# Six layers: linear, cross and causal attention with quantised feed-forwards

A Trainium2 kernel in raw Bass, and a series of changes to it. Each change is traced through the code, then its result is given.

Six layers run in turn, each ending in a layer norm whose batch 0 is applied by ScalarE and batch 1 by VectorE into one of two `X` buffers. TensorE does the projections, score products and transposes into eight PSUM banks, ScalarE does exponentials and copies, VectorE does maxima, residuals and scales, and the Pool engine quantises weights and reduces across partitions. The causal layer loops over 32 heads: `first_pass` writes scores for the row maxima that `head_maxima` takes, and `LEAD` trips later `second_pass` writes transposed scores that ScalarE exponentiates. First passes alternate between banks 0 to 2 and banks 3 to 5 for heads below `LEAD`, then keep to banks 0 to 2, while second passes use banks 3 to 5. Named semaphores such as `s_psum` and `max_ready` order the engines; `step` orders dependent instructions on VectorE itself.

## The inputs

The reference program's inputs, by name, type and shape:

~~~text
x: float32 [2, 512, 128]
ctx_1024: float32 [2, 32, 128]
mask_BxSxS2_bf0: bool [2, 512, 32]
mask_BxS2_bf0: bool [2, 32]
mask_Bx1xSxS2_if1: int32 [2, 1, 512, 32]
L0_attn_qkv_w: float32 [384, 128]
L0_attn_qkv_b: float32 [384]
L0_attn_proj_w: float32 [128, 128]
L0_attn_proj_b: float32 [128]
L0_xattn_Wq: float32 [128, 128]
L0_xattn_bq: float32 [128]
L0_xattn_Wk: float32 [128, 128]
L0_xattn_bk: float32 [128]
L0_xattn_Wv: float32 [128, 128]
L0_xattn_bv: float32 [128]
L0_xattn_Wo: float32 [128, 128]
L0_xattn_bo: float32 [128]
L0_ffn_w1: float32 [512, 128]
L0_ffn_b1: float32 [512]
L0_ffn_w2: float32 [128, 512]
L0_ffn_b2: float32 [128]
L1_attn_Wq: float32 [128, 128]
L1_attn_Wk: float32 [128, 128]
L1_attn_Wv: float32 [128, 128]
L1_attn_Wo: float32 [128, 128]
L1_attn_bo: float32 [128]
L1_xattn_Wv: float32 [128, 128]
L1_xattn_Wk: float32 [128, 128]
L1_xattn_Wq: float32 [128, 128]
L1_xattn_Wo: float32 [128, 128]
L1_xattn_bo: float32 [128]
L1_ffn_W1: float32 [512, 128]
L1_ffn_b1: float32 [512]
L1_ffn_W2: float32 [128, 512]
L1_ffn_b2: float32 [128]
~~~

## The kernel

This version passes the check below. Parts that the changes do not touch are left out, as marked.

~~~python
from contextlib import ExitStack
import numpy as np
import concourse.bass as bass
from concourse import mybir
from concourse.alu_op_type import AluOpType as ALU
F32 = mybir.dt.float32
BF16 = mybir.dt.bfloat16
U8 = mybir.dt.uint8
I32 = mybir.dt.int32
ACT = mybir.ActivationFunctionType
AX = mybir.AxisListType
RMAX = bass.bass_isa.ReduceOp.max
RADD = bass.bass_isa.ReduceOp.add
B, S, D, H, S2, F = 2, 512, 128, 16, 32, 512
HD = D // H
P = 128
NT = B * S // P
TB = S // P
T = B * S
FC = F // P
SCALE = 1.0 / float(np.sqrt(HD))
ATTN = {0: 0, 1: 1, 3: 2, 4: 3}
TILED = {0: 0, 1: 1, 4: 2}
OUT_W = {0: "proj", 1: "xo0", 3: "ao", 4: "xo1"}
LAG = 4
ROUND = 1.5 * 2.0 ** 23
NEG = -1e30
W_AT = {}
# ... lines 29 to 33 left out
W_COLS = _c
C_AT = {"bq": 0, "bk": 1, "xbq": 2, "xbk": 3, "b1": 4}
C_COLS = 4 + FC
R_AT = {}
# ... lines 38 to 41 left out
R_COLS = _c
K_AT = {}
# ... lines 44 to 48 left out
K_COLS = _c
K_FIRST = K_AT["causal"][0]
QKV_W = 3 * D
def constants():
    k = np.zeros((P, K_COLS), np.float32)
    p = np.arange(P)
    def put(name, a):
        k[:, K_AT[name][0]:K_AT[name][1]] = a.reshape(P, -1)
    put("ident", np.eye(P))
    put("headblk", (p[:, None] // HD == p[None, :] // HD))
    put("head16", (p[:, None] // HD == np.arange(H)[None, :]))
    put("pairmask", (p[:, None] // HD % 2 == np.arange(2)[None, :])
        & ((p[:, None] < 16 * PRODUCTS) | ((p[:, None] // 16 == PRODUCTS) & (p[:, None] % HD < 3))))
    put("causal", np.where(p[None, :] > p[:, None], NEG, 0.0))
    put("causalT", np.where(p[:, None] > p[None, :], NEG, 0.0))
    hk = np.arange(H * S2)
    put("blkK", (p[:, None] // HD == hk[None, :] // S2))
    v = np.zeros((P, 4, D + H))
    for j in range(4):
        v[:, j, :D] = (p[None, :] // HD == 4 * j + p[:, None] // S2)
        v[:, j, D:] = (np.arange(H)[None, :] == 4 * j + p[:, None] // S2)
    put("blkV", v)
    put("rep", np.where(p[:, None] < S2, p[:, None] == hk[None, :] % S2, 0.0))
    return k
PRODUCTS = 6
K_STACKS = ((0, 3), (3, 2), (5, 1))
K_READS = len(K_STACKS)
PAIRS = H // 2
ROWS1 = 16 * PRODUCTS
ROWS2 = ROWS1 + 16
COL1 = {3: 0, 2: 512, 0: 896, 1: 1024}
COL2 = {0: 0, 1: 512, 3: 896, 2: 1024}
HEADW = 1280
NH = B * H
QUAD = 4
EW = 32
LEAD = 5
def build(nc, x, xT, wT, cols, rows, consts, ctxT, w1, w2, g1, g2, m0, m1, out):
    ctx = ExitStack()
    with ctx:
        def sb(name, shape, dt=F32):
            return ctx.enter_context(nc.sbuf_tensor(name, shape, dt))
        names = {}
        def sem(name):
            if name not in names:
                names[name] = ctx.enter_context(nc.semaphore(name))
            return names[name]
        ps = ctx.enter_context(nc.psum_tensor("ps", [P, 8, 512], F32))
        bounceQ = nc.dram_tensor("bounceQ", (B, PRODUCTS * P, S), BF16, kind="Internal").ap()
        bounceK = nc.dram_tensor("bounceK", (B, 3 * P, S), BF16, kind="Internal").ap()
        def bank(n):
            return ps[:, n, :]
        W = sb("W", [P, W_COLS])
        C = sb("C", [P, C_COLS])
        R = sb("R", [P, R_COLS])
        K = sb("K", [P, K_COLS])
        XTQ = sb("XTQ", [P, 3 * T])
        XT = [XTQ[:, i * T:(i + 1) * T] for i in range(2)]
        QT = XTQ[:, 2 * T:3 * T]
        PE_ = XTQ[:, 0:2 * HEADW].rearrange("p (a n) -> p a n", a=2)
        X = [sb(f"X{i}", [P, NT, D]) for i in range(2)]
        XB = sb("XB", [P, NT, D])
        RES = sb("RES", [P, NT, D])
# ... lines 112 to 119 left out
        ATT = sb("ATT", [P, NT, D])
        ATTT = sb("ATTT", [P, T])
# ... lines 122 to 126 left out
        HH = sb("HH", [P, FC * T])
        QKV = HH[:, 0:NT * 3 * D].rearrange("p (t c) -> p t c", t=NT)
        KS = HH[:, :].bitcast(BF16).rearrange("p (h n) -> p h n", h=PAIRS)
        scratch = sb("scratch", [P, 3 * T])
        KT, QE, KE = (scratch[:, i * T:(i + 1) * T] for i in range(3))
        SS = scratch[:, 0:T].rearrange("p (a h k) -> p a h k", a=2, h=H)
        PP = scratch[:, T:2 * T].rearrange("p (a n) -> p a n", a=2)
        PT = scratch[:, 2 * T:3 * T].rearrange("p (a n) -> p a n", a=2)
        parts = scratch[:, :].bitcast(BF16).rearrange("p (a c n) -> p a c n", a=2, c=3)
        QC, KC = parts[:, 0], parts[:, 1]
        KUall = [sb(f"KU{u}", [P, PAIRS * T], BF16) for u in range(2)]
        KU = [a[:, :].rearrange("p (h n) -> p h n", h=PAIRS) for a in KUall]
        HQ = KUall[0][:, 0:FC * T]
        XQ = KUall[0][:, 4 * T:5 * T]
        XQT = KUall[0][:, 5 * T:6 * T]
        xqf = KUall[0][:, 6 * T:8 * T].bitcast(F32)
        WNAMES = ("w1n", "w2n", "g1n", "g2n")
        WN = {n: KUall[1][:, 2 * F * i:2 * F * (i + 1)].bitcast(F32) for i, n in enumerate(WNAMES)}
        WQ = {n: KUall[1][:, F * (8 + i):F * (9 + i)] for i, n in enumerate(WNAMES)}
# ... lines 146 to 159 left out
        CT = sb("CT", [P, B * S2])
        CR = sb("CR", [P, B, 4, S2])
        xk = sb("xk", [P, 2, B * S2])
        KB = sb("KB", [P, 2, B, H, S2])
        VB = sb("VB", [P, 2, B, 4, D + H])
# ... lines 165 to 171 left out
        MB = sb("MB", [S2, 2, T], BF16)
# ... lines 173 to 175 left out
        VA = sb("VA", [P, NT, H, EW])
        QS = sb("QS", [P, PAIRS, T], BF16)
        negm = sb("negm", [P, NT, H])
        nrest = sb("nrest", [P, TB, QUAD])
        NS = sb("NS", [P, NT, H, HD], BF16)
        OT = sb("OT", [P, S])
        rz = sb("rz", [P, 2, TB, QUAD])
        WQT = {n: sb(n + "t", [P, F], BF16) for n in WN}
# ... lines 184 to 190 left out
        HQT = sb("HQT", [P, 2, F], BF16)
# ... lines 192 to 199 left out
        def w(name):
            return W[:, W_AT[name][0]:W_AT[name][1]]
        def row(name):
            return R[:, R_AT[name][0]:R_AT[name][1]]
        def k(name):
            return K[:, K_AT[name][0]:K_AT[name][1]]
        def tile(t, n=P):
            return slice(t * n, (t + 1) * n)
        def batch(b):
            return slice(b * TB, (b + 1) * TB)
        def heads(a):
            return a.unsqueeze(2).to_broadcast([P, a.shape[1], HD])
        def split(a, n):
            return a.rearrange("p (a b) -> p a b", b=n)
# ... lines 214 to 258 left out
        def _(pool):
            chain = [0]
            def step(ins):
                chain[0] += 1
                ins.then_inc(sem("pool_step"), 1)
                pool.wait_ge(sem("pool_step"), chain[0])
# ... lines 265 to 270 left out
            pool.wait_ge(sem("consts0_loaded"), 16)
            nc.gpsimd.tensor_copy(identB[:, :], k("ident")).then_inc(sem("identB_ready"), 1)
            pool.wait_ge(sem("ctx_loaded"), 16)
            for b in range(B):
# ... lines 275 to 313 left out
            def integers(n, g, scales, ternary):
                for j in range(scales):
                    sl = slice(j * F // scales, (j + 1) * F // scales)
                    last = nc.gpsimd.tensor_scalar(wtmp[:, sl], WN[g][:, sl], winv[:, n + j:n + j + 1], ROUND, ALU.mult, ALU.add)
                step(last)
                if ternary:
                    step(nc.gpsimd.tensor_scalar(wtmp[:, :], wtmp[:, :], ROUND + 1.0, ROUND - 1.0, ALU.min, ALU.max))
                nc.gpsimd.tensor_scalar(WQ[g][:, :], wtmp[:, :], ROUND, None, ALU.subtract).then_inc(sem(g + "_quantised"), 1)
                pool.wait_ge(sem(g + "_quantised"), 1)
            for n in range(2):
# ... lines 324 to 334 left out
            ln_pool(1)
            pool.wait_ge(sem("xmax_ready"), 1)
            nc.gpsimd.partition_all_reduce(fall[:, 0:1], fs[:, 0:1], P, RMAX).then_inc(sem("xall_ready"), 1)
            pool.wait_ge(sem("hmax_ready"), 1)
            nc.gpsimd.partition_all_reduce(fall[:, 1:2], fs[:, 1:2], P, RMAX).then_inc(sem("hall_ready"), 1)
            for l in range(2, 6):
                ln_pool(l)
        @block.scalar
        def _(act):
            def ln_apply(l):
                act.wait_ge(sem("ln_rstd"), B * l + 1)
                for t in range(TB):
                    last = nc.scalar.activation(X[(l + 1) % 2][:, t, :], RES[:, t, :], ACT.Identity,
                                                bias=nbias[:, t:t + 1], scale=rstd[:, t:t + 1])
                last.then_inc(sem("ln_applied0"), 1)
            def weights_copy(first):
                for n in (first, first + 1):
                    act.wait_ge(sem("wT_psum"), n + 1)
                    nc.scalar.copy(WQT[WNAMES[n]][:, :], bank(n).bitcast(BF16)[:, 0:F]).then_inc(sem("wT_ready"), 1)
            def xt_copy(l, b):
                act.wait_ge(sem("xT_psum"), B * (l - 1) + b + 1)
                nc.scalar.copy(XT[l % 2][:, b * S:(b + 1) * S], bank(4 + b)).then_inc(sem("xT_ready"), 1)
            def att_copy(l, b):
                act.wait_ge(sem("attT_psum"), B * ATTN[l] + b + 1)
                nc.scalar.copy(ATTT[:, b * S:(b + 1) * S], bank(4 + b)).then_inc(sem("attT_ready"), 1)
            def cross(l, n):
                for b in range(B):
                    xt_copy(l, b)
                    act.wait_ge(sem("xq_psum"), B * n + b + 1)
                    nc.scalar.activation(QT[:, b * S:(b + 1) * S], bank(4 + b), ACT.Identity,
                                         bias=C[:, 2:3] if n == 0 else 0.0).then_inc(sem("xq_ready"), 1)
                for t in range(NT):
                    act.wait_ge(sem("xs_shifted"), NT * n + t + 1)
                    if t >= 2:
                        act.wait_ge(sem("xp_transposed"), NT * n + t - 1)
                    nc.scalar.activation(PP[:, t % 2, :], SS[:, t % 2, :, :].rearrange("p h k -> p (h k)"), ACT.Exp,
                                         scale=SCALE).then_inc(sem("xp_ready"), 1)
                    if t == NT - 1:
                        att_copy(l, 0)
                    act.wait_ge(sem("xp_transposed"), NT * n + t + 1)
                    if t >= 2:
                        act.wait_ge(sem("xo_psum"), NT * n + t - 1)
                    nc.scalar.copy(PT[:, t % 2, :], bank(2 + t % 2)).then_inc(sem("xpT_ready"), 1)
                att_copy(l, 1)
                if l == 1:
                    weights_copy(0)
                ln_apply(l)
# ... lines 382 to 392 left out
            for n in range(2):
                act.wait_ge(sem("xk_psum"), 2)
                nc.scalar.activation(xk[:, n, :], ps[:, 7, n * 64:n * 64 + 64], ACT.Identity,
                                     bias=C[:, 3:4] if n == 0 else 0.0).then_inc(sem("xk_ready"), 1)
            act.wait_ge(sem("eps_set"), 1)
            for b in range(B):
# ... lines 399 to 426 left out
            for n in range(LEAD - 1, NH + LEAD + 1):
# ... lines 428 to 436 left out
                if 0 <= c < NH:
# ... lines 438 to 440 left out
                    nc.scalar.activation(PE_[:, c % 2, :], ps[:, 3:6, :].rearrange("p a b -> p (a b)")[:, 0:HEADW],
                                         ACT.Exp, scale=SCALE).then_inc(sem("aexp_ready"), 1)
                if c >= QUAD and c % QUAD == 0:
                    g = c // QUAD - 1
                    act.wait_ge(sem("pv_done"), c)
# ... lines 446 to 458 left out
                    nc.scalar.activation(sl, sl, ACT.Gelu).then_inc(sem("gh_ready"), 1)
                if t >= LAG:
                    u = t - LAG
                    act.wait_ge(sem("ghT_psum"), u + 1)
                    if u >= 2:
                        act.wait_ge(sem("gy_psum"), u - 1)
                    nc.scalar.copy(HQT[:, u % 2, :], bank(4 + u % 2).bitcast(BF16)[:, 0:F]).then_inc(sem("ghT_ready"), 1)
            ln_apply(5)
        @block.vector
        def _(dve):
            chain = [0]
            def step(ins):
                chain[0] += 1
                ins.then_inc(sem("dve_step"), 1)
                dve.wait_ge(sem("dve_step"), chain[0])
            def layer_norm(l, residual):
                for b in range(B):
                    residual(b)
                    for t in range(b * TB, (b + 1) * TB):
                        last = nc.vector.bn_stats(stats[:, t, :], RES[:, t, :])
                    step(last)
                    for t in range(b * TB, (b + 1) * TB):
                        last = nc.vector.bn_aggr(mv[:, t, :], stats[:, t, :])
                    step(last)
                    sl = batch(b)
                    if b == 0:
                        nc.vector.tensor_scalar(nmean[:, sl], mv[:, sl, 0], -1.0, None, ALU.mult)
                    nc.vector.tensor_scalar(varp[:, sl], mv[:, sl, 1], 1e-5, None, ALU.add).then_inc(sem("ln_var"), 1)
                dve.wait_ge(sem("ln_rstd"), B * l + 2)
                for t in range(TB, NT):
                    last = nc.vector.tensor_scalar(X[(l + 1) % 2][:, t, :], RES[:, t, :], mv[:, t, 0:1], rstd[:, t:t + 1],
                                                   ALU.subtract, ALU.mult)
                last.then_inc(sem("ln_applied1"), 1)
            def attn_residual(l, order):
                def residual(b):
                    dve.wait_ge(sem("y_psum"), B * l + b + 1)
                    dve.wait_ge(sem("xb_ready"), B * order + b + 1)
                    step(nc.vector.tensor_tensor(RES[:, batch(b), :], split(bank(4 + b), D), XB[:, batch(b), :], ALU.add))
                return residual
            def cross(l, n):
                for t in range(NT + 3):
                    if t < NT:
                        dve.wait_ge(sem("xs_psum"), NT * n + t + 1)
                        s3 = split(bank(t % 2), S2)
                        step(nc.vector.tensor_reduce(xmax[:, t, :], s3, AX.X, ALU.max))
                        if t >= 2:
                            dve.wait_ge(sem("xp_ready"), NT * n + t - 1)
                        nc.vector.tensor_tensor(SS[:, t % 2, :, :], s3, xmax[:, t, :].unsqueeze(2).to_broadcast([P, H, S2]),
                                                ALU.subtract).then_inc(sem("xs_shifted"), 1)
                    if t >= 3:
                        u = t - 3
                        dve.wait_ge(sem("xo_psum"), NT * n + u + 1)
                        o = bank(6 + u % 2)
                        step(nc.vector.reciprocal(xz[:, u % 2, :], o[:, D:D + H]))
                        if n == 0:
                            step(nc.vector.tensor_scalar(xv[:, u % 2, :], xmax[:, u, :], NEG / 2, None, ALU.is_gt))
                            step(nc.vector.tensor_tensor(xz[:, u % 2, :], xz[:, u % 2, :], xv[:, u % 2, :], ALU.mult))
                        nc.vector.tensor_tensor(split(ATT[:, u, :], HD), split(o[:, 0:D], HD), heads(xz[:, u % 2, :]),
                                                ALU.mult).then_inc(sem("att_ready"), 1)
            def int8_scales(n, by_chunk, at):
                dve.wait_ge(sem(n + "_loaded"), 16)
                c = FC if by_chunk else 1
                step(nc.vector.tensor_reduce(wam[:, at:at + c], split(WN[n][:, :], F // c), AX.X, ALU.max,
                                             apply_absolute_value=True))
                step(nc.vector.tensor_scalar(ws[:, at:at + c], wam[:, at:at + c], 1e-8, 1.0 / 127.0, ALU.max, ALU.mult))
                nc.vector.reciprocal(winv[:, at:at + c], ws[:, at:at + c]).then_inc(sem(n + "_scaled"), 1)
            def ternary_sums():
                for n, g in enumerate(("g1n", "g2n")):
                    dve.wait_ge(sem(g + "_loaded"), 16)
                    nc.vector.tensor_reduce(gsum[:, n:n + 1], WN[g][:, :], AX.X, ALU.add, apply_absolute_value=True
                                            ).then_inc(sem("gabs_ready"), 1)
            def ternary_scales():
                for n, g in enumerate(("g1n", "g2n")):
                    dve.wait_ge(sem("gall_ready"), n + 1)
                    step(nc.vector.tensor_scalar(ws[:, 5 + n:6 + n], gall[:, n:n + 1], 1.0 / (F * D), 1e-5, ALU.mult, ALU.max))
                    nc.vector.reciprocal(winv[:, 5 + n:6 + n], ws[:, 5 + n:6 + n]).then_inc(sem(g + "_scaled"), 1)
            def block_keys():
                dve.wait_ge(sem("consts_loaded"), 16)
                for n in range(2):
                    dve.wait_ge(sem("xk_ready"), n + 1)
                    for b in range(B):
                        last = nc.vector.tensor_tensor(KB[:, n, b, :, :], split(k("blkK"), S2),
                                                       xk[:, n, tile(b, S2)].unsqueeze(1).to_broadcast([P, H, S2]), ALU.mult)
                    last.then_inc(sem("kb_ready"), 1)
# ... lines 543 to 574 left out
            for b in range(B):
                dve.wait_ge(sem("sum_psum"), b + 1)
                for a in range(2):
                    step(nc.vector.tensor_tensor(wcon[:, b, a, :], ps[:, 2 + b, tile(a, H)], k("head16"), ALU.mult))
                    step(nc.vector.tensor_reduce(sums[:, b, a:a + 1], wcon[:, b, a, :], AX.X, ALU.add))
                    step(nc.vector.tensor_scalar(sums[:, b, a:a + 1], sums[:, b, a:a + 1], 1e-6, None, ALU.add))
                    last = nc.vector.tensor_scalar(wcon[:, b, a, :], k("head16"), sums[:, b, a:a + 1], None, ALU.mult)
                    if a == 0:
                        step(last)
# ... lines 584 to 587 left out
            for b in range(B):
                dve.wait_ge(sem("con_psum"), b + 1)
                step(nc.vector.tensor_scalar(alloc_in[:, b, :], ps[:, 2 + b, 0:TB * H], 1e-6, 1.0, ALU.add, ALU.min))
                nc.vector.tensor_scalar(alloc_in[:, b, :], alloc_in[:, b, :], -1.0, None, ALU.max).then_inc(sem("con_clipped"), 1)
            for b in range(B):
                dve.wait_ge(sem("comp_ready"), b + 1)
# ... lines 594 to 596 left out
                last.then_inc(sem("vcomp_ready"), 1)
            int8_scales("w1n", True, 0)
            int8_scales("w2n", False, FC)
            for b in range(B):
                dve.wait_ge(sem("kv_psum"), b + 1)
                nc.vector.tensor_tensor(kvm[:, b, :], ps[:, 4 + b, 0:D], k("headblk"), ALU.mult).then_inc(sem("kvm_ready"), 1)
                step(nc.vector.reciprocal(zr[:, b, :], ps[:, 4 + b, D:D + H]))
                dve.wait_ge(sem("alloc_ready"), b + 1)
                step(nc.vector.scalar_tensor_tensor(fa[:, b, :], fa[:, b, :], float(S), den[:, b, 0, :], ALU.mult, ALU.mult))
                step(nc.vector.tensor_tensor(split(fa[:, b, :], H), split(fa[:, b, :], H),
                                             zr[:, b, :].unsqueeze(1).to_broadcast([P, TB, H]), ALU.mult))
                if b == 0:
                    block_values(1)
            for b in range(B):
                dve.wait_ge(sem("fo_psum"), b + 1)
                nc.vector.tensor_tensor(ATT[:, b * TB:(b + 1) * TB, :].rearrange("p t (h d) -> p (t h) d", d=HD),
                                        split(bank(b), HD), heads(fa[:, b, :]), ALU.mult).then_inc(sem("att_ready"), TB)
            ternary_scales()
            layer_norm(0, attn_residual(0, 0))
            cross(1, 0)
            layer_norm(1, attn_residual(1, 1))
            dve.wait_ge(sem("ln_applied0"), 2)
            dve.wait_ge(sem("ln_applied1"), 2)
            step(nc.vector.tensor_reduce(fs[:, 0:1], X[0][:, :, :], AX.XY, ALU.max))
            nc.vector.tensor_copy(fs[:, 2:3], fs[:, 0:1]).then_inc(sem("xmax_ready"), 1)
            dve.wait_ge(sem("xall_ready"), 1)
            step(nc.vector.tensor_scalar(fs[:, 4:5], fall[:, 0:1], 1e-8, 1.0 / 255.0, ALU.max, ALU.mult))
            step(nc.vector.reciprocal(fs[:, 5:6], fs[:, 4:5]))
            dve.wait_ge(sem("xT_ready"), B * 1 + 2)
            step(nc.vector.tensor_scalar(xqf[:, :], XT[0][:, :], fs[:, 5:6], 0.0, ALU.mult, ALU.max))
            nc.vector.tensor_scalar(XQT[:, :], xqf[:, :], ROUND, ROUND, ALU.add, ALU.subtract).then_inc(sem("xint_ready"), 1)
            step(nc.vector.tensor_scalar(sc1[:, :], ws[:, 0:FC], fs[:, 4:5], None, ALU.mult))
            step(nc.vector.reciprocal(isc1[:, :], sc1[:, :]))
            step(nc.vector.tensor_tensor(bq1[:, :], C[:, 4:4 + FC], isc1[:, :], ALU.mult))
            step(nc.vector.tensor_scalar(bq1[:, :], bq1[:, :], ROUND, ROUND, ALU.add, ALU.subtract))
            nc.vector.tensor_tensor(bq1[:, :], bq1[:, :], sc1[:, :], ALU.mult).then_inc(sem("f1_scales"), 1)
            for n in range(FC * B):
                j, b = n // B, n % B
                dve.wait_ge(sem("fh_ready"), n + 1)
                last = nc.vector.tensor_reduce(hmax[:, n:n + 1], HH[:, j * T + b * S:j * T + (b + 1) * S], AX.X, ALU.max)
            step(last)
            step(nc.vector.tensor_reduce(fs[:, 1:2], hmax[:, :], AX.X, ALU.max))
            nc.vector.tensor_copy(fs[:, 3:4], fs[:, 1:2]).then_inc(sem("hmax_ready"), 1)
            dve.wait_ge(sem("hall_ready"), 1)
            step(nc.vector.tensor_scalar(fs[:, 6:7], fall[:, 1:2], 1e-8, 1.0 / 255.0, ALU.max, ALU.mult))
            step(nc.vector.reciprocal(fs[:, 7:8], fs[:, 6:7]))
            for b in range(B):
                for j in range(FC):
                    sl = slice(j * T + b * S, j * T + (b + 1) * S)
                    last = nc.vector.tensor_scalar(HH[:, sl], HH[:, sl], fs[:, 7:8], ROUND, ALU.mult, ALU.add)
                step(last)
                for j in range(FC):
# ... lines 649 to 651 left out
            dve.wait_ge(sem("srow_psum"), 1)
            step(nc.vector.tensor_scalar(srow[:, :], ps[:, 4, 0:D], fs[:, 6:7], None, ALU.mult))
            step(nc.vector.reciprocal(irow[:, :], srow[:, :]))
            step(nc.vector.tensor_tensor(brow[:, :], row("res2"), irow[:, :], ALU.mult))
# ... lines 656 to 658 left out
            def ffn_residual(b):
                dve.wait_ge(sem("y_psum"), B * 2 + b + 1)
                step(nc.vector.tensor_tensor(RES[:, batch(b), :], split(bank(6 + b), D),
                                             srow[:, :].unsqueeze(1).to_broadcast([P, TB, D]), ALU.mult))
                step(nc.vector.tensor_tensor(RES[:, batch(b), :], RES[:, batch(b), :], XB[:, batch(b), :], ALU.add))
            layer_norm(2, ffn_residual)
            for b in range(B):
                sl = slice(b * S, (b + 1) * S)
                for n, (name, C3) in enumerate((("q", QC), ("k", KC))):
                    dve.wait_ge(sem(f"{name}_high"), b + 1)
                    if b:
                        dve.wait_ge(sem(f"{name}_split"), b)
                    else:
                        dve.wait_ge(sem("ln_applied1"), 3)
                    nc.vector.tensor_tensor(rest[:, n, :], bank(2 * n + b), C3[:, 0, sl], ALU.subtract
                                            ).then_inc(sem(f"{name}_rest"), 1)
                for n, (name, C3) in enumerate((("q", QC), ("k", KC))):
                    dve.wait_ge(sem(f"{name}_middle"), b + 1)
                    dve.wait_ge(sem(f"{name}_rest"), b + 1)
# ... lines 678 to 680 left out
                dve.wait_ge(sem("av_psum"), b + 1)
                nc.vector.tensor_copy(VA[:, b * TB:(b + 1) * TB, :, 0:HD].rearrange("p t h d -> p (t h) d"),
                                      split(bank(6 + b), HD)).then_inc(sem("va_ready"), 1)
            def mask_keys(chunk):
                b, r = chunk // (PAIRS // 2), 2 * (chunk % (PAIRS // 2))
                sl = slice(b * S, (b + 1) * S)
                dve.wait_ge(sem(f"k_stacked{b}"), 16 * K_READS)
                if chunk == 0:
                    dve.wait_ge(sem("ks_ones"), 1)
                for u in range(2):
                    last = nc.vector.tensor_scalar(KU[u][:, r:r + 2, sl], KS[:, r:r + 2, sl], k("pairmask")[:, u:u + 1], None,
                                                   ALU.mult)
                last.then_inc(sem("ku_ready"), 1)
            def head_maxima(n):
                b, h = n // H, n % H
                dve.wait_ge(sem("s_psum"), n + 1)
                at = 3 * (n % 2) if n < LEAD else 0
                flat = ps[:, at:at + 3, :].rearrange("p a b -> p (a b)")
                for i in range(TB):
                    last = nc.vector.tensor_reduce(negm[:, b * TB + i, h:h + 1], flat[:, COL1[i]:COL1[i] + P * (i + 1)],
                                                   AX.X, ALU.max, negate=True)
                last.then_inc(sem("max_ready"), 1)
            def split_maxima(g):
                dve.wait_ge(sem("max_ready"), QUAD * (g + 1))
                b, h = g * QUAD // H, g * QUAD % H
                m = negm[:, b * TB:(b + 1) * TB, h:h + QUAD]
                high, middle, low = (NS[:, b * TB:(b + 1) * TB, h:h + QUAD, c] for c in range(3))
                step(nc.vector.tensor_copy(high, m))
                step(nc.vector.tensor_tensor(nrest[:, :, :], m, high, ALU.subtract))
                step(nc.vector.tensor_copy(middle, nrest[:, :, :]))
                nc.vector.tensor_tensor(low, nrest[:, :, :], middle, ALU.subtract).then_inc(sem("ns_ready"), 1)
            def normalise(g):
                dve.wait_ge(sem("oT_psum"), g + 1)
                b, h = g * QUAD // H, g * QUAD % H
                o = bank(6 + g % 2).rearrange("p (t j e) -> p t j e", t=TB, j=QUAD)
                step(nc.vector.reciprocal(rz[:, g % 2, :, :], o[:, :, :, HD]))
                for t in range(TB):
                    last = nc.vector.tensor_tensor(split(ATT[:, b * TB + t, h * HD:(h + QUAD) * HD], HD), o[:, t, :, 0:HD],
                                                   heads(rz[:, g % 2, t, :]), ALU.mult)
                last.then_inc(sem("quad_ready"), 1)
            dve.wait_ge(sem("ns_cleared"), 1)
            for chunk in range(2):
                mask_keys(chunk)
            for n in range(NH + LEAD + 3):
                if n < NH:
                    head_maxima(n)
                    if n % QUAD == QUAD - 1:
                        split_maxima(n // QUAD)
                    if n % 2 == 0 and 2 + n // 2 < PAIRS:
                        mask_keys(2 + n // 2)
                if n >= LEAD + 2 and (n - LEAD - 2) % QUAD == QUAD - 1:
                    normalise((n - LEAD - 2) // QUAD)
            layer_norm(3, attn_residual(3, 2))
            cross(4, 1)
            layer_norm(4, attn_residual(4, 3))
            dve.wait_ge(sem("ln_applied0"), 5)
            dve.wait_ge(sem("ln_applied1"), 5)
            step(nc.vector.tensor_reduce(tsc[:, 0, :], X[1][:, :, :], AX.X, ALU.max, apply_absolute_value=True))
            step(nc.vector.tensor_scalar(tsc[:, 0, :], tsc[:, 0, :], 1e-5, 1.0 / 127.0, ALU.max, ALU.mult))
            step(nc.vector.reciprocal(tsc[:, 1, :], tsc[:, 0, :]))
            step(nc.vector.tensor_scalar(tsc[:, 0, :], tsc[:, 0, :], ws[:, 5:6], None, ALU.mult))
# ... lines 742 to 765 left out
            def ternary_residual(b):
                dve.wait_ge(sem("gy_psum"), TB * (b + 1))
                dve.wait_ge(sem("xb_ready"), B * 4 + b + 1)
                for t in range(b * TB, (b + 1) * TB):
                    last = nc.vector.scalar_tensor_tensor(RES[:, t, :], ps[:, 6 + b, tile(t % TB)], tsc[:, 2, t:t + 1],
                                                          XB[:, t, :], ALU.mult, ALU.add)
                step(last)
            layer_norm(5, ternary_residual)
        @block.tensor
        def _(pe):
            mm = nc.tensor.matmul
            def project(dst, name, src, b):
                return mm(dst, w(name), src[:, b * S:(b + 1) * S], start=True, stop=True)
            def transpose_att(l, b):
                if l == 3:
                    pe.wait_ge(sem("quad_ready"), H // QUAD * (b + 1))
                else:
                    pe.wait_ge(sem("att_ready"), NT * TILED[l] + TB * (b + 1))
                for i in range(TB):
                    last = nc.tensor.transpose(bank(4 + b)[:, tile(i)], ATT[:, b * TB + i, :], k("ident"))
                last.then_inc(sem("attT_psum"), 1)
            def project_out(l, b):
                pe.wait_ge(sem("attT_ready"), B * ATTN[l] + b + 1)
                for i in range(TB):
                    last = mm(bank(4 + b)[:, tile(i)], ATTT[:, tile(b * TB + i)], w(OUT_W[l]), start=True, stop=True)
                last.then_inc(sem("y_psum"), 1)
            def attention_tail(l):
                for b in range(B):
                    transpose_att(l, b)
                for b in range(B):
                    project_out(l, b)
            def transpose_x(l, b):
                pe.wait_ge(sem(f"ln_applied{b}"), l)
                for i in range(TB):
                    last = nc.tensor.transpose(bank(4 + b)[:, tile(i)], X[l % 2][:, b * TB + i, :], k("ident"))
                last.then_inc(sem("xT_psum"), 1)
            def queries(l, n, b):
                transpose_x(l, b)
                pe.wait_ge(sem("xT_ready"), B * (l - 1) + b + 1)
                project(bank(4 + b), f"xq{n}", XT[l % 2], b).then_inc(sem("xq_psum"), 1)
            def cross(l, n):
                queries(l, n, 0)
                pe.wait_ge(sem("xq_ready"), B * n + 1)
                for t in range(NT + 2):
                    if t < NT:
                        if t >= 2:
                            pe.wait_ge(sem("xs_shifted"), NT * n + t - 1)
                        mm(bank(t % 2), QT[:, tile(t)], KB[:, n, t // TB, :, :].rearrange("p h k -> p (h k)"),
                           start=True, stop=False)
                        mm(bank(t % 2), MB[:, n, tile(t)], repB[:, :], start=False, stop=True).then_inc(sem("xs_psum"), 1)
                    if t == 0:
                        queries(l, n, 1)
                    if t == TB - 1:
                        pe.wait_ge(sem("xq_ready"), B * n + B)
                    if t == NT:
                        transpose_att(l, 0)
                    if 1 <= t <= NT:
                        u = t - 1
                        pe.wait_ge(sem("xp_ready"), NT * n + u + 1)
                        if u >= 2:
                            pe.wait_ge(sem("xpT_ready"), NT * n + u - 1)
                        for j in range(4):
                            last = nc.tensor.transpose(bank(2 + u % 2)[:, tile(j)], PP[:, u % 2, tile(j)], k("ident"))
                        last.then_inc(sem("xp_transposed"), 1)
                    if t == NT:
                        project_out(l, 0)
                    if t >= 2:
                        u = t - 2
                        pe.wait_ge(sem("xpT_ready"), NT * n + u + 1)
                        if u >= 2:
                            pe.wait_ge(sem("att_ready"), NT * TILED[l] + u - 1)
                        for j in range(4):
                            last = mm(bank(6 + u % 2)[:, 0:D + H], PT[:, u % 2, tile(j)], VB[:, n, u // TB, j, :],
                                      start=(j == 0), stop=(j == 3))
                        last.then_inc(sem("xo_psum"), 1)
                transpose_att(l, 1)
                project_out(l, 1)
# ... lines 843 to 848 left out
            for t in range(NT):
                if t >= 4:
                    pe.wait_ge(sem("qkv_biased"), t - 3)
                mm(ps[:, 4 + t % 4, 0:3 * D], XT[0][:, tile(t)], w("qkv"), start=True, stop=True).then_inc(sem("qkv_psum"), 1)
            pe.wait_ge(sem("fqk_ready"), 2)
            for b in range(B):
# ... lines 855 to 863 left out
            for n in range(2):
                mm(ps[:, 7, n * 64:n * 64 + 64], w(f"xk{n}"), CT[:, :], start=True, stop=True).then_inc(sem("xk_psum"), 1)
            pe.wait_ge(sem("ctxrep_ready"), 1)
            for n in range(2):
                for b in range(B):
                    mm(ps[:, 6, tile(2 * n + b)], CR[:, b, :, :].rearrange("p a k -> p (a k)"), w(f"xv{n}"),
                       start=True, stop=True).then_inc(sem("xv_psum"), 1)
            for b in range(B):
                pe.wait_ge(sem("den_ready"), b + 1)
# ... lines 873 to 916 left out
            for n in range(FC * B):
# ... lines 918 to 920 left out
                if n >= 4:
                    pe.wait_ge(sem("fh_ready"), n - 3)
                mm(bank(n % 4), WQT["w1n"][:, tile(j)], XQT[:, b * S:(b + 1) * S], start=True, stop=True).then_inc(sem("fh_psum"), 1)
            mm(ps[:, 4, 0:D], ws[:, FC:FC + 1].to_broadcast([P, P]), k("ident"), start=True, stop=True).then_inc(sem("srow_psum"), 1)
            for b in range(B):
                pe.wait_ge(sem("hq_ready"), b + 1)
                for i in range(TB):
                    t = b * TB + i
                    for j in range(FC):
                        last = mm(bank(6 + b)[:, tile(i)], HQ[:, j * T + t * P:j * T + (t + 1) * P], WQT["w2n"][:, tile(j)],
                                  start=(j == 0), stop=(j == FC - 1))
                last.then_inc(sem("y_psum"), 1)
            for b in range(B):
                transpose_x(3, b)
                pe.wait_ge(sem("xT_ready"), B * 2 + b + 1)
                project(bank(b), "aq", XT[1], b).then_inc(sem("aq_psum"), 1)
                project(bank(2 + b), "ak", XT[1], b).then_inc(sem("ak_psum"), 1)
                for i in range(TB):
                    last = mm(bank(6 + b)[:, tile(i)], XT[1][:, tile(b * TB + i)], w("av"), start=True, stop=True)
                last.then_inc(sem("av_psum"), 1)
            pe.wait_ge(sem("q_rest"), B)
            pe.wait_ge(sem("k_rest"), B)
            pe.wait_ge(sem("va_ready"), B)
            pe.wait_ge(sem("va_ones"), 1)
            pe.wait_ge(sem("causal_ready"), 1)
            def first_pass(n):
                b, h = n // H, n % H
                r, u = h // 2, h % 2
                t0 = b * TB
                if n >= 2:
                    pe.wait_ge(sem("max_ready"), n - 1 if n < LEAD else n)
                at = 3 * (n % 2) if n < LEAD else 0
                flat = ps[:, at:at + 3, :].rearrange("p a b -> p (a b)")
                for i in (3, 2, 0, 1):
                    o = flat[:, COL1[i]:COL1[i] + P * (i + 1)]
                    mm(o, QS[0:ROWS1, r, tile(t0 + i)], KU[u][0:ROWS1, r, t0 * P:(t0 + i + 1) * P], start=True, stop=True)
                    last = mm(o[:, i * P:(i + 1) * P], identB[:, :], causalB[:, :], start=False, stop=True,
                              skip_group_check=True)
                last.then_inc(sem("s_psum"), 1)
            def transpose_maxima(g):
                b, h = g * QUAD // H, g * QUAD % H
                pe.wait_ge(sem("ns_ready"), g + 1)
                if g >= 2:
                    pe.wait_ge(sem("quad_ready"), g - 1)
                for r in range(QUAD // 2):
                    for t in range(TB):
                        last = nc.tensor.transpose(split(bank(6 + g % 2).bitcast(BF16), S)[ROWS1:ROWS2, r, tile(t)],
                                                   NS[:, b * TB + t, h + 2 * r:h + 2 * r + 2, :].rearrange("p u c -> p (u c)"),
                                                   identB[:, :])
                last.then_inc(sem("negm_psum"), 1)
            def second_pass(c):
                b, h = c // H, c % H
                r, u = h // 2, h % 2
                t0 = b * TB
                if c % QUAD == 0:
                    pe.wait_ge(sem("negmT_ready"), c // QUAD + 1)
                if c == 0:
                    pe.wait_ge(sem("max_ready"), LEAD)
                else:
                    pe.wait_ge(sem("aexp_ready"), c)
                flat = ps[:, 3:6, :].rearrange("p a b -> p (a b)")
                for i in (0, 1, 3, 2):
                    o = flat[:, COL2[i]:COL2[i] + P * (TB - i)]
                    q = slice((t0 + i) * P, (t0 + TB) * P)
                    mm(o, KU[u][0:ROWS2, r, tile(t0 + i)], QS[0:ROWS2, r, q], start=True, stop=True)
                    last = mm(o[:, 0:P], identB[:, :], causalTB[:, :], start=False, stop=True, skip_group_check=True)
                last.then_inc(sem("sT_psum"), 1)
            def weigh(c):
                b, h = c // H, c % H
                j = h % QUAD
                pe.wait_ge(sem("aexp_ready"), c + 1)
                for i in range(TB):
                    last = mm(bank(6 + c // QUAD % 2)[EW * j:EW * (j + 1), i * P:S], VA[:, b * TB + i, h, :],
                              PE_[:, c % 2, COL2[i]:COL2[i] + P * (TB - i)], start=(i == 0), stop=(i == TB - 1))
                last.then_inc(sem("pv_done"), 1)
            def transpose_outputs(g):
                pe.wait_ge(sem("o_ready"), g + 1)
                for t in range(TB):
                    last = nc.tensor.transpose(bank(6 + g % 2)[:, tile(t)], OT[:, tile(t)], k("ident"))
                last.then_inc(sem("oT_psum"), 1)
            for n in range(NH + LEAD + 3):
                c = n - LEAD
                if n < NH and n % H == 0:
                    pe.wait_ge(sem(f"q_stacked{n // H}"), 16)
                if n < NH and n % 4 == 0:
                    pe.wait_ge(sem("ku_ready"), n // 4 + 1)
                if c >= -1 and (c + 1) % QUAD == 0 and c + 1 < NH:
                    transpose_maxima((c + 1) // QUAD)
                if n < NH:
# ... lines 1010 to 1023 left out
            for t in range(NT + LAG + 1):
                if t < NT:
                    if t >= 4:
                        pe.wait_ge(sem("gh_biased"), t - 3)
                    mm(bank(t % 4), XQT[:, tile(t)], WQT["g1n"][:, :], start=True, stop=True).then_inc(sem("gh_psum"), 1)
                if LAG <= t < NT + LAG:
                    u = t - LAG
# ... lines 1031 to 1044 left out
def kernel(**inputs):
# ... lines 1046 to 1072 left out
    for name, v in arrays.items():
        v = np.ascontiguousarray(v)
        fed["in_" + name] = v
        aps.append(nc.dram_tensor("in_" + name, v.shape, mybir.dt.from_np(v.dtype), kind="ExternalInput").ap())
    out = nc.dram_tensor("out_0", (B, S, D), F32, kind="ExternalOutput").ap()
# ... lines 1078 to 1081 left out
~~~

## The check

Each version is built for the chip and then run in the instruction-level simulator with its race detector on. The run must end, and the outputs must be finite and agree with the reference within bounds. A version can fail by a data race (a PSUM bank conflict among them), a semaphore race, a deadlock, NaN or inf, wrong values, a read of memory that it has not written, or a refusal by the build. The simulator fills memory that was never written with NaN and refuses most reads of bytes that still belong to an earlier tile.

## Change 1, to the kernel above

~~~diff
--- before.py
+++ after.py
@@ -471,7 +471,7 @@
                 chain[0] += 1
                 ins.then_inc(sem("dve_step"), 1)
                 dve.wait_ge(sem("dve_step"), chain[0])
-            def layer_norm(l, residual):
+            def layer_norm(l, residual, first_batch=None):
                 for b in range(B):
                     residual(b)
                     for t in range(b * TB, (b + 1) * TB):
@@ -484,6 +484,9 @@
                     if b == 0:
                         nc.vector.tensor_scalar(nmean[:, sl], mv[:, sl, 0], -1.0, None, ALU.mult)
                     nc.vector.tensor_scalar(varp[:, sl], mv[:, sl, 1], 1e-5, None, ALU.add).then_inc(sem("ln_var"), 1)
+                if first_batch:
+                    dve.wait_ge(sem("ln_applied0"), l + 1)
+                    first_batch()
                 dve.wait_ge(sem("ln_rstd"), B * l + 2)
                 for t in range(TB, NT):
                     last = nc.vector.tensor_scalar(X[(l + 1) % 2][:, t, :], RES[:, t, :], mv[:, t, 0:1], rstd[:, t:t + 1],
@@ -614,11 +617,11 @@
             ternary_scales()
             layer_norm(0, attn_residual(0, 0))
             cross(1, 0)
-            layer_norm(1, attn_residual(1, 1))
-            dve.wait_ge(sem("ln_applied0"), 2)
+            layer_norm(1, attn_residual(1, 1),
+                       lambda: nc.vector.tensor_reduce(fs[:, 2:3], X[0][:, batch(0), :], AX.XY, ALU.max))
             dve.wait_ge(sem("ln_applied1"), 2)
-            step(nc.vector.tensor_reduce(fs[:, 0:1], X[0][:, :, :], AX.XY, ALU.max))
-            nc.vector.tensor_copy(fs[:, 2:3], fs[:, 0:1]).then_inc(sem("xmax_ready"), 1)
+            step(nc.vector.tensor_reduce(fs[:, 3:4], X[0][:, batch(1), :], AX.XY, ALU.max))
+            nc.vector.tensor_tensor(fs[:, 0:1], fs[:, 2:3], fs[:, 3:4], ALU.max).then_inc(sem("xmax_ready"), 1)
             dve.wait_ge(sem("xall_ready"), 1)
             step(nc.vector.tensor_scalar(fs[:, 4:5], fall[:, 0:1], 1e-8, 1.0 / 255.0, ALU.max, ALU.mult))
             step(nc.vector.reciprocal(fs[:, 5:6], fs[:, 4:5]))
~~~

`layer_norm` gains a `first_batch` callback, and layer 1 uses it to take the maximum of `X[0]` over batch 0 before batch 1 is normalised, combining the two partial maxima afterwards in `fs[:, 0:1]`. Two things are to be checked: whether `ln_applied0` reaches `l + 1` without needing anything VectorE does later, and whether `fs[:, 2:3]` and `fs[:, 3:4]` are both complete when the `tensor_tensor` reads them.

`ln_apply(1)` on ScalarE writes tiles 0 to 3 of `X[0]` and adds the second count to `ln_applied0`, so `l + 1` is 2. It waits for `ln_rstd` at 3. VectorE has issued both `ln_var` increments of the layer before the new wait, and its own next wait already asks `ln_rstd` for 4. Ahead of `ln_apply(1)`, `att_copy(1, 1)` rests on 16 `att_ready` counts, 8 from layer 0 and 8 from `cross(1, 0)`. `weights_copy(0)` concerns `w1n` and `w2n`, scaled by `int8_scales` much earlier. The chain uses only VectorE work that precedes the wait.

The reduce into `fs[:, 2:3]` carries no `step`. Four `tensor_scalar` instructions follow, the last raising `ln_applied1` to 2, and VectorE waits for that. The Trainium skill's PSUM page calls VectorE's queue strict FIFO, and its page "VectorE: DVE Perf Modes" reports that a single intervening VectorE op already removes a stale read of an earlier op's result. The reduce into `fs[:, 3:4]` comes next, under `step`.

Both halves are therefore complete when the `tensor_tensor` reads them, and its `xmax_ready` releases the Pool engine's read of `fs[:, 0:1]`.

Verdict: it passes the check.

Result: the version passed the check.

## Change 2, to the kernel above

~~~diff
--- before.py
+++ after.py
@@ -975,7 +975,7 @@
                 if c % QUAD == 0:
                     pe.wait_ge(sem("negmT_ready"), c // QUAD + 1)
                 if c == 0:
-                    pe.wait_ge(sem("max_ready"), LEAD)
+                    pe.wait_ge(sem("max_ready"), TB * LEAD)
                 else:
                     pe.wait_ge(sem("aexp_ready"), c)
                 flat = ps[:, 3:6, :].rearrange("p a b -> p (a b)")
~~~

The wait on `max_ready` that precedes the first `second_pass` is raised from `LEAD` to `TB * LEAD`. Two things are to be checked: whether `head_maxima` can raise `max_ready` to that count from the `first_pass` calls that TensorE issues before this wait, and whether the wait covers every read of banks 3 to 5 by `head_maxima` before `second_pass(0)` writes them.

`head_maxima` ends with `last.then_inc(sem("max_ready"), 1)`, one count per head, and `first_pass` likewise adds one to `s_psum` per head. `TB * LEAD` is 4 × 5 = 20, so the wait asks for the maxima of heads 0 to 19. With `c = n - LEAD`, `second_pass(0)` belongs to TensorE's trip `n = 5`, when only heads 0 to 5 have had their first pass.

TensorE therefore stops with `s_psum` at 6. VectorE finishes `head_maxima(5)`, bringing `max_ready` to 6, and enters `head_maxima(6)`, where `dve.wait_ge(sem("s_psum"), n + 1)` needs 7. The seventh count comes from `first_pass(6)`, which lies behind TensorE's wait in its own stream. TensorE needs 14 more heads from VectorE, and VectorE needs the next head from TensorE.

On the second place, heads 1 and 3 are the ones below `LEAD` with `at` equal to 3. Head 3's reads are counted when `max_ready` is 4, so 20 does cover banks 3 to 5. The writes it guards are never issued, because neither engine can move.

Verdict: it deadlocks.

Result: the version deadlocked.

~~~text
DeadlockException: Deadlock detected!
simulate(): machine quiescent with 66 timeline(s) still parked — deadlock:
  core 0 I-1164: parked on SemWait { wait: SyncWait { sync_type: semaphore, id: 229, ant_name: Some("s_psum"), wait_mode: sem_ge_imm, wait_value: Some(7), wait_reg: None }, receive_overhead_ns: 7 }
  core 0 I-1165: parked on DeviceAcquire { device: Engine { engine: DVE, component: WAIT_STAGE }, role: OTHER, parts: DeviceParts { mask: 65535, mode: 0 } }
  core 0 I-1166: parked on DeviceAcquire { device: Engine { engine: DVE, component: WAIT_STAGE }, role: OTHER, parts: DeviceParts { mask: 65535, mode: 0 } }
  core 0 I-1167: parked on DeviceAcquire { device: Engine { engine: DVE, component: WAIT_STAGE }, role: OTHER, parts: DeviceParts { mask: 65535, mode: 0 } }
[cut]
~~~

## Change 3, to the kernel above

~~~diff
--- before.py
+++ after.py
@@ -77,12 +77,14 @@
 ROWS1 = 16 * PRODUCTS
 ROWS2 = ROWS1 + 16
 COL1 = {3: 0, 2: 512, 0: 896, 1: 1024}
+FIRST_ORDER = (3, 2, 0, 1)
+BANK_READS = {0: 1, 1: 3, 3: 4}
 COL2 = {0: 0, 1: 512, 3: 896, 2: 1024}
 HEADW = 1280
 NH = B * H
 QUAD = 4
 EW = 32
-LEAD = 5
+LEAD = 6
 def build(nc, x, xT, wT, cols, rows, consts, ctxT, w1, w2, g1, g2, m0, m1, out):
     ctx = ExitStack()
     with ctx:
~~~

`LEAD` goes from 5 to 6, and the constants `FIRST_ORDER` and `BANK_READS` are defined beside it. Two things are to be checked: whether the `max_ready` waits in `first_pass` and `second_pass(0)` still cover the last reader of each PSUM region they overwrite, and whether the TensorE, ScalarE and VectorE loops, all offset by `LEAD`, still meet each other's waits in an order that can finish.

`at = 3 * (n % 2) if n < LEAD else 0` now alternates for heads 0 to 5, in `first_pass` and `head_maxima` alike. Heads 2 to 5 wait for `max_ready` at `n - 1`, which counts the reads of head `n - 2`, the previous holder of the same banks. Head 6 returns to banks 0 to 2, last held by head 4, and waits for 6. Each later head waits for `n`, its predecessor's reads. `second_pass(0)` waits for 6, which includes head 5, the last reader of banks 3 to 5. The overwrites that these waits guard are covered.

`second_pass(0)` belongs to trip 6, after `first_pass(5)`, so count 6 can arrive. `transpose_maxima(g)` falls in TensorE trip `4g + 5`; `split_maxima(g)` runs in VectorE trip `4g + 3` and needs no first pass after `first_pass(4g + 3)`. `first_pass(n)` needs VectorE trips up to `n - 2` finished, where `normalise` stands at head `n - LEAD - 4`, which is `c - 4` for any `LEAD`. ScalarE's loop runs from `LEAD - 1` to `NH + LEAD`, so it moves with `second_pass`. VectorE's loop has 41 trips and `normalise(7)` falls in trip 39, so the loops can finish.

Verdict: it passes the check.

Result: the version passed the check.
